# A change to a kernel

A Trainium2 kernel in raw Bass. Each change is traced through the code before it is run; then its result is given, and at the end why.

## The inputs

From the reference program:

~~~python
kernel_name = 'mk_seq_preln_d1_jaxref_r4_6e9f82'
~~~

The reference program's inputs, by name, type and shape:

~~~text
L0_attn_u: float32 [4, 2048, 256]
L0_attn_W_in: float32 [1024, 256]
L0_attn_b_in: float32 [1024]
L0_attn_W_x: float32 [48, 512]
L0_attn_b_x: float32 [48]
L0_attn_W_dt: float32 [512, 16]
L0_attn_b_dt: float32 [512]
L0_attn_A_log: float32 [512, 16]
L0_attn_D: float32 [512]
L0_attn_W_out: float32 [256, 512]
L0_attn_b_out: float32 [256]
L0_ffn_Wg: float32 [4, 256]
L0_ffn_bg: float32 [4]
L0_ffn_Wi: float32 [1024, 256]
L0_ffn_Wo: float32 [256, 1024]
L0_ffn_A: float32 [4, 4, 256]
L0_ffn_B: float32 [4, 1024, 4]
~~~

## The kernel

This version passes the check below. Parts that the changes do not touch are left out, as marked.

~~~python
from contextlib import ExitStack
import concourse.bass as bass
from concourse import mybir
F32 = mybir.dt.float32
F32R = mybir.dt.float32r
ALU = mybir.AluOpType
ACT = mybir.ActivationFunctionType
AX = mybir.AxisListType.X
P = 128
BATCH, SEQ, D = 4, 2048, 256
DI, NS, RANK = 512, 16, 16
FF, NE, LR = 1024, 4, 4
T = 512
NC = BATCH * SEQ // T
TT = T // P
KD = D // P
M = DI // P
J = P // 32
KG = NS // 4
STEPS = M * KG
UNITS = STEPS * J
NF = FF // P
# ... lines 23 to 302 left out
def split_table(table):
    rows = [[[x.strip() for x in part.split(",") if x.strip()] for part in row.split("|")] for row in table]
    return [row + [[]] * (J - len(row)) for row in rows]
SIDE = {"pe": split_table(PE_SIDE), "act": split_table(ACT_SIDE), "dve": split_table(DVE_SIDE),
        "pool": split_table(POOL_SIDE), "sp": split_table(SP_SIDE)}
LAST = {"pe": split_table(PE_LAST), "act": split_table(ACT_LAST), "dve": split_table(DVE_LAST),
        "pool": split_table(POOL_LAST), "sp": split_table(SP_LAST)}
END = {"pe": split_table(PE_END), "act": split_table(ACT_END), "dve": split_table(DVE_END),
       "pool": split_table(POOL_END), "sp": split_table(SP_END)}
AHEAD = {"pre": 1, "main": 0, "post": -1, "late": -2}
LN1 = ["N0 pre", "N1 pre", "O1 pre"]
FIRST = dict(SIDE, dve=[[LN1] + [[]] * (J - 1)] + [[[x for x in part if x not in LN1] for part in row]
                                                   for row in SIDE["dve"][1:]],
             pool=[[[x for x in part if x not in ("O1 pre", "V0 pre", "U0 pre")] for part in row] for row in SIDE["pool"]])
FIRST["act"] = [[[x for x in part if x not in ("D2 pre", "D3 pre")] for part in row] for row in SIDE["act"]]
LATER = {(1, 0): ["D2 main"], (1, 2): ["D3 main"], (2, 1): ["L1 main"]}
SECOND = dict(SIDE, act=[[[x for x in part if x != "L1 main"] + LATER.get((s, j), []) for j, part in enumerate(row)]
                         for s, row in enumerate(SIDE["act"])])
def tables(c):
    if isinstance(c, int) and c >= NC - 1:
        return LAST if c == NC - 1 else END
    return (FIRST if c < 0 else SECOND) if isinstance(c, int) and c <= 0 else SIDE
def parts_of(c):
    got = set()
    if 0 <= c < NC:
        got.add("main")
    if c + 1 < NC:
        got.add("pre")
    if 0 <= c - 1 < NC:
        got.add("post")
    if 0 <= c - 2 < NC:
        got.add("late")
    return got
def bank_jobs(c):
    for s, row in enumerate(tables(c)["pe"]):
        for j, part in enumerate(row):
            for x in part:
                name, when = x.split()
                if c == NC and when == "post":
                    if name[0] in "FJ":
                        continue
                    name = {"Y": "F", "Z": "J"}.get(name[0], name[0]) + name[1]
                if name[0] in BANK_JOBS and name != "C1":
                    yield name, when, J * s + j
def freed_at(c, name, when):
    letter = name[0]
    if letter == "F":
        engine, by = "dve" if c == NC and when == "post" else "act", name
    elif letter == "K":
        engine, by = "dve", name
    elif letter == "C":
        engine, by = "act", "C1"
    elif letter == "E":
        engine, by = "dve", "S" + name[1]
    elif letter == "H":
        engine, by = "dve", f"H{LAST_H}"
    else:
        engine, by = "act", {"J": "S"}.get(letter, letter) + name[1]
    for s, row in enumerate(tables(c)[engine]):
        for j, part in enumerate(row):
            for x in part:
                if x[:2] == by and (c < NC - 1 or x.split()[1] == when):
                    return J * s + j + UNITS * (PHASE[x.split()[1]] - PHASE[when])
def assign_banks():
# ... lines 367 to 372 left out
    fills, count = {}, [0] * (BANKS + J + 1)
# ... lines 374 to 394 left out
def used(name, c, ahead):
    if isinstance(c, int):
# ... lines 397 to 401 left out
def block_program(nc, u, w_in, b_in, w_x, b_x, w_dt, b_dt, a_log, d_skip, w_out, b_out, w_ga, b_g, w_i, w_o,
                  lora_b, ident_in, nsum_in, tri_in, out):
    with ExitStack() as ctx:
        def sb(name, shape, dt=F32):
            return ctx.enter_context(nc.sbuf_tensor(name, shape, dt))
        def sem(name):
            return ctx.enter_context(nc.semaphore(name))
        bc_dram = nc.dram_tensor("bc_scratch", (2, NS, T), F32, kind="Internal").ap()
        rep_dram = nc.dram_tensor("rep_scratch", (2, M, P, T), F32, kind="Internal").ap()
# ... lines 411 to 418 left out
        ident = sb("ident", [P, P])
# ... lines 420 to 432 left out
        xin = sb("xin", [P, TT, D])
        xn_t = [sb(f"xn_t{i}", [P, KD, T]) for i in range(2)]
        x_t = [sb(f"x_t{i}", [P, M, T]) for i in range(2)]
        dbc = sb("dbc", [P, T])
        dt_st = sb("dt_st", [P, T], F32R)
        z_dt = sb("z_dt", [P, 2, T])
        e_dt = sb("e_dt", [P, 2, T])
# ... lines 440 to 443 left out
        b_rep = sb("b_rep", [P, KG, T])
        c_rep = sb("c_rep", [P, KG, T])
        dt_rep = [sb(f"dt_rep{i}", [P, J, T]) for i in range(2)]
        dx_rep = [sb(f"dx_rep{i}", [P, J, T]) for i in range(2)]
        hs = [sb(f"hs{i}", [P, J, T]) for i in range(4)]
# ... lines 449 to 459 left out
        st1 = sb("st1", [P, TT, 6])
        mv1 = sb("mv1", [P, TT, 2])
        rs1 = sb("rs1", [P, TT])
        nt1 = sb("nt1", [P, TT])
# ... lines 464 to 481 left out
        decay = ctx.enter_context(nc.psum_tensor("decay", [P, J, T], F32))
        y_ps = ctx.enter_context(nc.psum_tensor("y_ps", [P, T], F32))
        banks = [ctx.enter_context(nc.psum_tensor(f"bank{i}", [P, 512], F32)) for i in range(BANKS)]
        banks += [decay[:, j, :] for j in range(J)] + [y_ps]
        filled = [sem(f"filled{i}") for i in range(len(banks))]
        freed = [sem(f"freed{i}") for i in range(len(banks))]
        (w_first, w_later, zeroed, a_ready, raw_rounded, weights_split, xin_loaded, ln1_part, ln1_root, ln1_newton, xn_ready,
         dt_hi, exp_dt, log_dt, delta_ready, dx_ready, bc_stored, ln2_var, ln1_halved,
         ln2_halved) = (sem(n) for n in (
            "w_first", "w_later", "zeroed", "a_ready", "raw_rounded", "weights_split", "xin_loaded", "ln1_part", "ln1_root",
            "ln1_newton", "xn_ready", "dt_hi", "exp_dt", "log_dt", "delta_ready", "dx_ready",
            "bc_stored", "ln2_var", "ln1_halved", "ln2_halved"))
        rep_stored = [sem(f"rep_stored{m}") for m in range(M)]
        dt_loaded = [sem(f"dt_loaded{i}") for i in range(2)]
        dx_loaded = [sem(f"dx_loaded{i}") for i in range(2)]
        b_loaded = [sem(f"b_loaded{k}") for k in range(KG)]
        c_loaded = [sem(f"c_loaded{k}") for k in range(KG)]
        (decay_ready, input_ready, scan_done, state_kept, prod_vector, prod_pool, nsum_done, gated_ready,
         bound_z, exp_z, log_z, sig_ready) = (sem(n) for n in (
            "decay_ready", "input_ready", "scan_done", "state_kept", "prod_vector", "prod_pool", "nsum_done",
            "gated_ready", "bound_z", "exp_z", "log_z", "sig_ready"))
        (xr_loaded, ln2_part, ln2_root, ln2_newton, x2_ready, router, router_exp, r1_ready,
         z2_ready) = (sem(n) for n in (
            "xr_loaded", "ln2_part", "ln2_root", "ln2_newton", "x2_ready", "router", "router_exp",
            "r1_ready", "z2_ready"))
        sp_turn, dve_turn, last_sums = sem("sp_turn"), sem("dve_turn"), sem("last_sums")
        skip_ready, bound_ready = sem("skip_ready"), sem("bound_ready")
        mask_step, second_step, weight_step = sem("mask_step"), sem("second_step"), sem("weight_step")
        weights_ready = sem("weights_ready")
# ... lines 511 to 516 stand in the diff
            return len(V_PAIRS) * c + V_PAIRS.index((s, h)) + 1
        def pool_products(c, s):
            return len(POOL_STEPS) * c + POOL_STEPS.index(s) + 1
        out_stored = [sem(f"out_stored{t}") for t in range(TT)]
        block = ctx.enter_context(nc.Block())
        def at_least(eng, s, value):
            if not (isinstance(value, int) and value <= 0):
# ... lines 524 to 526 left out
        def is_last(q):
            return isinstance(q, int) and q == NC - 1
# ... lines 529 to 534 left out
        def wait_read(eng, c, when, letter, numbers, own=None):
            latest = {}
            for n in numbers:
                b, count = used(f"{letter}{n}", c, AHEAD[when])
                order = used(f"{letter}{n}", c if isinstance(c, int) else LOOP_FROM, AHEAD[when])[1]
# ... lines 540 to 544 left out
        def sweep(eng, body):
            for c in range(-1, LOOP_FROM):
                body(c, c % BATCH, parts_of(c))
            with eng.Fori(0, (LOOP_TO - LOOP_FROM) // BATCH) as turn:
                for off in range(BATCH):
                    body(turn * BATCH + (LOOP_FROM + off), (LOOP_FROM + off) % BATCH, parts_of(LOOP_FROM))
# ... lines 551 to 556 left out
        def newton(eng, g, i, q):
            rs, nt, nw, root, steps, halved = ((rs1, nt1, nw1, ln1_root, ln1_newton, ln1_halved) if i == 1
# ... lines 559 to 561 left out
            g.tensor_tensor(nw[:, 1], nw[:, 0], nw[:, 3], ALU.mult).then_inc(steps, 1)
            eng.wait_ge(steps, NEWTON_STEPS * q + 1)
            g.tensor_tensor(nw[:, 2], nw[:, 1], consts[:, 1], ALU.add).then_inc(steps, 1)
            eng.wait_ge(steps, NEWTON_STEPS * q + 2)
            g.tensor_tensor(rs[:], rs[:], nw[:, 2], ALU.mult).then_inc(steps, 1)
            eng.wait_ge(steps, NEWTON_STEPS * q + 3)
            g.tensor_tensor(nt[:], nw[:, 4], rs[:], ALU.mult).then_inc(steps, 1)
        raw_lora = hs[2][:].rearrange("p a t -> p (a t)").rearrange("p (a t) -> p a t", a=2)
        raw_b_out = hs[3][:, 0, 0:D]
        first_loads = ((w_in_sb[:], w_in), (ident[:], ident_in), (b_in_sb[:], b_in), (high_z[:], b_in[:, M:2 * M]),
                       (w_x_sb[:], w_x), (b_x_sb[:], b_x), (hs[1][:, 0, :], w_dt), (b_dt_sb[:], b_dt),
                       (a_sb[:], a_log), (d_sb[:], d_skip), (nsum[:], nsum_in))
        later_loads = ((raw_lora, lora_b), (w_out_sb[:], w_out), (w_ga_sb[:], w_ga), (tri[:], tri_in),
                       (b_g_sb[:], b_g), (raw_b_out, b_out), (w_i_sb[:], w_i), (w_o_sb[:], w_o))
        def wait_first(eng):
            eng.wait_ge(w_first, 16 * len(first_loads))
        def wait_later(eng):
# ... lines 579 to 585 stand in the diff
                sp.dma_start(dst, src).then_inc(w_later, 16)
            def load_rep(c, m):
                for kind, dst, loaded in ((1, dx_rep, dx_loaded), (0, dt_rep, dt_loaded)):
                    for n in range(4):
                        sp.dma_start(dst[m % 2][32 * n:32 * n + 32, :, :],
                                     rep_dram[kind, m].rearrange("(j d) t -> d j t", j=J)).then_inc(loaded[m % 2], 16)
            def load_bc(which, k):
                dst, s = ((b_rep, b_loaded), (c_rep, c_loaded))[which]
                for n in range(4):
                    sp.dma_start(dst[32 * n:32 * n + 32, k, :],
                                 bc_dram[which, 4 * k + n:4 * k + n + 1, :].to_broadcast([32, T])).then_inc(s[k], 16)
            def waits(*needs):
                for s_, at in needs:
                    at_least(sp, s_, at)
                    if not isinstance(at, int):
                        sp.sem_inc(sp_turn, 1)
            def filled_by(name, c, ahead):
                b, count = used(name, c, ahead)
                return filled[b], count
            def read_by(name, c, ahead):
                b, count = used(name, c, ahead)
                return freed[b], count
            def store_rep(c, pair):
                back = [(loaded[i], 128 * c - (64 if pair == 0 else 0)) for loaded in (dt_loaded, dx_loaded) for i in range(2)]
                waits(*back, (delta_ready, 2 * c + pair + 1), (dx_ready, 2 * c + pair + 1))
                for i in (1, 0) if isinstance(c, int) and c == 0 and pair == 0 else range(2):
                    for kind, src in ((1, z_dt), (0, e_dt)):
                        sp.dma_start(rep_dram[kind, 2 * pair + i], src[:, i, :]).then_inc(rep_stored[2 * pair + i], 16)
            def chunk_rows(dram, c):
                return dram[bass.ds(c, 1)]
            def store_out(t, when, job, c, par):
                dst = chunk_rows(out, chunk_of(c, when))
                waits(read_by(f"K{t}", c, AHEAD[when]), (out_stored[t], 16 * chunk_of(c, when)))
                sp.dma_start(dst[:, t * P:(t + 1) * P, :].rearrange("o p d -> p (o d)"),
                             x1[odd_of(par, when)][:, t, :]).then_inc(out_stored[t], 16)
            def body(c, par, parts):
                def past(m):
                    return (decay_ready, UNITS * c + KG * J * m), (input_ready, STEPS * c + KG * m)
# ... lines 624 to 627 left out
                for s in range(STEPS):
# ... lines 629 to 636 left out
                    if "pre" in parts and s == 2 and (not isinstance(c, int) or c + 2 < NC):
                        src = chunk_rows(u, c + 2)
                        waits(filled_by("A1", c, 1))
                        sp.dma_start(xin[:], src.rearrange("o (t p) d -> p (o t) d", p=P)).then_inc(xin_loaded, 16)
                    if "main" in parts and s == 4:
                        store_rep(c, 1)
                    for _, t, when, job in side("sp", c, s, 0, parts):
                        store_out(t, when, job, c, par)
                    if "pre" in parts and s == 8:
                        back = [(x[kk], 64 * (c + 1)) for kk in range(KG) for x in (b_loaded, c_loaded)]
                        waits(read_by("C0", c, 1), *back)
                        sp.dma_start(bc_dram[0], dbc[16:32, :]).then_inc(bc_stored, 16)
                        sp.dma_start(bc_dram[1], dbc[48:64, :]).then_inc(bc_stored, 16)
                    if "main" in parts and s == 11:
                        src = chunk_rows(u, c)
                        if "post" in parts:
                            waits(filled_by("G1", c, -1))
                        sp.dma_start(xr[:], src.rearrange("o (t p) d -> p (o t) d", p=P)).then_inc(xr_loaded, 16)
# ... lines 655 to 658 left out
                    if "main" in parts and "pre" in parts and s >= 12:
                        if s == 12:
                            waits((bc_stored, 32 * (c + 2)))
                        waits((input_ready, STEPS * c + s + 1))
# ... lines 663 to 673 left out
            sweep(sp, body)
            for t in range(TT):
                sp.wait_ge(out_stored[t], 16 * NC)
        @block.tensor
        def _(pe):
            def warm(turns):
                for _ in range(turns):
# ... lines 681 to 695 stand in the diff
            def wait_scans(b):
                if b < BANKS + J:
                    h = (b - BANKS) // 2
                    pe.wait_ge(prod_vector, vector_products(NC - 1, STEPS - 1, h))
# ... lines 700 to 702 left out
            def job_pe(letter, i, when, job, c, par):
                q, odd = chunk_of(c, when), odd_of(par, when)
                if letter == "C" and i == 1:
                    if isinstance(c, int) and c < 0:
# ... lines 707 to 711 left out
                if letter == "S":
                    t, half = divmod(i, 2)
                    pe.wait_ge(r1_ready, NP * q + i + 1)
                    pe.matmul(banks[used(f"J{i}", c, AHEAD[when])[0]][:], low_t[64:128, t * P:(t + 1) * P],
# ... lines 716 to 718 left out
                early = {"Y": "F", "Z": "J"}.get(letter)
# ... lines 720 to 729 left out
                if letter in "AG":
                    pe.wait_ge(xn_ready if letter == "A" else x2_ready, TT * (q + 1))
                    src = xin if letter == "A" else xr
                    for t in range(TT):
                        mm = pe.transpose(ps[:, t * P:(t + 1) * P], src[:, t, i * P:(i + 1) * P], ident[:])
                elif letter in "BE":
# ... lines 736 to 738 left out
                    for k in range(KD):
                        mm = pe.matmul(ps[:], w_in_sb[:, k, col:col + P], xn_t[odd][:, k, :], start=k == 0, stop=k == KD - 1)
                elif letter == "C":
                    for k in range(M):
                        needs("B", k)
                        mm = pe.matmul(ps[:], w_x_sb[:, k, :], x_t[odd][:, k, :], start=k == 0, stop=k == M - 1)
                elif letter == "D":
                    needs("C", 0)
                    mm = pe.matmul(ps[:], w_dt_st[:, i * P:(i + 1) * P], dt_st[:], start=True, stop=True)
                    if isinstance(c, int) and c < 0 and i == 1:
                        mm.then_inc(filled[b], 1)
# ... lines 750 to 752 left out
                elif letter in "YF":
                    ks = range(M) if not is_last(q) else range(M - 1) if letter == "Y" else range(M - 1, M)
                    if not is_last(q):
                        if i == 0:
                            pe.wait_ge(xr_loaded, 16 * (q + 1))
                        pe.matmul(ps[:, cols], ident[:], xr[:, i, :], start=True, stop=False)
# ... lines 759 to 764 left out
                    mm = pe.matmul(ps[:, cols], ones[:], b_out_st[:], start=False, stop=True, skip_group_check=is_last(q))
                elif letter == "H":
                    w = NE + NE * LR
                    needs("G", 0, 1)
                    for t in range(TT):
                        for k in range(KD):
                            mm = pe.matmul(ps[:, t * w:(t + 1) * w], x2_t[odd][:, k, t * P:(t + 1) * P], w_ga_sb[:, k, :],
                                           start=k == 0, stop=k == KD - 1)
                elif letter == "I":
                    needs("H", 0)
                    for t in range(TT):
                        mm = pe.transpose(ps[:, t * P:(t + 1) * P], pk[:, t].rearrange("p a b c d -> p (a b c d)"), ident[:])
                elif letter in "ZJ":
                    t, half = divmod(i, 2)
                    cols = slice(half * 512, (half + 1) * 512)
                    if letter == "J" and i == 0:
# ... lines 781 to 789 left out
                    mm = pe.matmul(ps[:], low_t[0:64, t * P:(t + 1) * P], lora_st[0:64, cols], start=False, stop=True,
                                   skip_group_check=is_last(q))
                elif letter == "T":
                    if is_last(q):
                        pe.wait_ge(last_sums, i + 1)
                        for f in range(4):
                            mm = pe.transpose(ps[:, f * P:(f + 1) * P], r1[i % 2][:, f * P:(f + 1) * P], ident[:])
                    else:
                        wait_read(pe, c, when, "J", [i], own=b)
                        for f in range(4):
                            for r in (r1, r2):
                                mm = pe.matmul(ps[:, f * P:(f + 1) * P], r[i % 2][:, f * P:(f + 1) * P], ident[:],
                                               start=r is r1, stop=r is r2, is_transpose=True)
                elif letter == "K":
                    needs("T", 2 * i, 2 * i + 1)
                    for f in range(NF):
                        mm = pe.matmul(ps[:, 0:D], r_t[:, f, :], w_o_sb[:, f, :], start=f == 0, stop=f == NF - 1)
# ... lines 807 to 812 stand in the diff
                    pe.wait_ge(prod_vector, vector_products(c, s, 0))
                    pe.wait_ge(prod_pool, pool_products(c, s))
                else:
                    pe.wait_ge(prod_vector, vector_products(c, s, 1))
                for j in range(J):
                    mm = pe.matmul(y_ps[32 * j:32 * j + 32, :], nsum[:], hs[s % 4][:, j, :], start=k == 0,
                                   stop=k == KG - 1, skip_group_check=True)
                mm.then_inc(nsum_done, 1)
                if k == 1:
                    pe.matmul(y_ps[:], skip[:, m, :], x_t[odd][:, m, :], start=False, stop=False, skip_group_check=True)
            def body(c, par, parts):
                if isinstance(c, int) and c == 0:
# ... lines 825 to 838 left out
        def _(act):
            nc.scalar.preload_act_table_set("natural_log_exp_and_others")
            act.wait_ge(zeroed, 1)
            def rates():
                nc.scalar.activation(a_sb[:], a_sb[:], ACT.Exp).then_inc(a_ready, 1)
                act.wait_ge(a_ready, 1)
                nc.scalar.mul(a_sb[:], a_sb[:], -1.0).then_inc(a_ready, 1)
                act.wait_ge(a_ready, 2)
            def first_block():
                wait_read(act, -1, "pre", "D", (0,))
# ... lines 849 to 858 stand in the diff
                    at_least(act, filled[b], count)
            def job_act(letter, i, when, job, c, par):
                q, odd = chunk_of(c, when), odd_of(par, when)
                big = not isinstance(q, int)
                if letter == "A":
                    if i == 0 and isinstance(c, int) and c < 0:
                        wait_first(act)
# ... lines 866 to 871 stand in the diff
                    nc.scalar.activation(x_t[odd][:, i, :], ps[:], ACT.Identity, bias=b_in_sb[:, i:i + 1]).then_inc(free, 1)
                elif letter == "F":
                    at_least(act, out_stored[i], 16 * (q - 1))
                    ps, free = wait_filled(act, job[:2], c, when)
                    nc.scalar.activation(x1[odd][:, i, :], ps[:, 0:D], ACT.Identity, accum_out=sum2[:, i:i + 1]).then_inc(free, 1)
                elif letter == "P":
# ... lines 878 to 880 left out
                    else:
                        if i == 1:
                            act.wait_ge(ln2_mean, q + 1)
                        for t in (2 * i - 2, 2 * i - 1):
                            last = nc.scalar.activation(xr[:, t, :], x1[odd][:, t, :], ACT.Square, bias=nw2[:, 4, t:t + 1],
                                                        accum_out=sq2[:, t:t + 1])
                        last.then_inc(ln2_var, 1)
# ... lines 888 to 893 left out
                    at_least(act, bc_stored, 32 * q)
                    ps, _ = wait_filled(act, job[:2], c, when)
                    nc.scalar.activation(dbc[:], ps[:], ACT.Identity, bias=b_x_sb[:, 0:1])
                    nc.scalar.activation(dt_st[:], ps[:], ACT.Identity, bias=b_x_sb[:, 0:1]).then_inc(dt_hi, 1)
# ... lines 898 to 904 stand in the diff
                    if isinstance(q, int) and q == 0 and i == 0:
                        first_block()
                elif letter == "L":
                    wait_read(act, c, when, "D", (2 * i, 2 * i + 1))
                    both = slice(1 if isinstance(q, int) and q == 0 and i == 0 else 0, 2)
                    nc.scalar.activation(e_dt[:, both, :], e_dt[:, both, :], ACT.Exp, scale=-1.0).then_inc(exp_dt, 1)
                elif letter == "M":
# ... lines 912 to 920 stand in the diff
                    if i == 0:
                        at_least(act, gated_ready, M * q)
                    else:
                        wait_read(act, c, when, "E", (i - 1,))
# ... lines 925 to 935 left out
                elif letter == "R":
                    mv, rs, nw, root, halved = (mv1, rs1, nw1, ln1_root, ln1_halved) if i == 1 else (mv2, rs2, nw2, ln2_root, ln2_halved)
                    var, over = mv[:, :, 1], 1.0
                    if i == 1:
                        act.wait_ge(ln1_part, 2 * (q + 1))
# ... lines 941 to 950 left out
                    nc.scalar.activation(rs[:], rs[:], ACT.Exp, scale=-0.5).then_inc(root, 1)
                    act.wait_ge(root, 3 * q + 2)
                    nc.scalar.activation(nw[:, 0], rs[:], ACT.Square).then_inc(root, 1)
                elif letter in "OQ":
# ... lines 955 to 960 stand in the diff
                    ps, free = wait_filled(act, job[:2], c, when)
                    nc.scalar.copy(x2_t[odd][:, i, :], ps[:]).then_inc(free, 1)
                elif letter == "X":
                    act.wait_ge(router, q + 1)
# ... lines 965 to 969 left out
                elif letter == "J":
# ... lines 971 to 975 left out
                elif letter == "S":
                    act.wait_ge(z2_ready, NP * q + i + 1)
                    b, _ = used(f"J{i}", c, AHEAD[when])
                    nc.scalar.activation(r2[i % 2][:], banks[b][:], ACT.Relu,
                                         scale=wgt[odd][:, 1, i // 2:i // 2 + 1]).then_inc(freed[b], 1)
                elif letter == "T":
                    wait_moved(f"K{(i // 2 - 1) % TT}", i, job, c, when)
                    ps, free = wait_filled(act, job[:2], c, when)
                    nc.scalar.copy(r_t[:, 4 * (i % 2):4 * (i % 2) + 4, :].rearrange("p f t -> p (f t)"), ps[:]).then_inc(free, 1)
            def body(c, par, parts):
                for s in range(STEPS):
                    m, k = divmod(s, KG)
                    for j in range(J):
                        if j in (0, 2) and s >= 1 and "main" in parts:
                            keep_state(c, par % BATCH, s - 1, j // 2)
# ... lines 991 to 1006 stand in the diff
                    act.wait_ge(scan_done, UNITS * c + J * (s + 1))
                    last = hs[s % 4][:, js, T - 1]
                else:
                    act.wait_ge(prod_vector, vector_products(c, s, h))
                    last = decay[:, js, T - 1]
                nc.scalar.copy(state[:, b, J * s + 2 * h:J * s + 2 * h + 2], last).then_inc(state_kept, 1)
            sweep(act, body)
        @block.vector
        def _(dve):
# ... lines 1016 to 1020 left out
            def split_weights(st, raw, done):
                v.tensor_copy(st[:], raw).then_inc(raw_rounded, 1)
                dve.wait_ge(raw_rounded, done)
                for lo in (32, 96):
                    last = v.tensor_tensor(st[lo:lo + 32], raw[lo:lo + 32], st[lo:lo + 32].bitcast(F32), ALU.subtract)
                last.then_inc(weights_split, 1)
            def spread_skip():
                v.tensor_scalar(high_z[:], high_z[:], BOUND, None, ALU.add).then_inc(bound_ready, 1)
                for m in range(M):
                    last = v.tensor_scalar(skip[:, m, :], ident[:], d_sb[:, m:m + 1], None, ALU.mult)
                last.then_inc(skip_ready, 1)
            def split_lora(st, raw, done):
                for choice in range(2):
                    half = slice(64 * choice, 64 * choice + 64)
                    last = v.tensor_copy(st[half], raw[half, choice])
                last.then_inc(raw_rounded, 1)
                dve.wait_ge(raw_rounded, done)
                for choice in range(2):
                    rest = slice(64 * choice + 32, 64 * choice + 64)
                    last = v.tensor_tensor(st[rest], raw[rest, choice], st[rest].bitcast(F32), ALU.subtract)
                last.then_inc(weights_split, 1)
# ... lines 1042 to 1047 stand in the diff
                    dve.sem_inc(dve_turn, 1)
                    for t in range(TT):
                        last = v.bn_aggr(mv[:, t, :], st[:, t, :])
                last.then_inc(part, 1)
# ... lines 1052 to 1059 stand in the diff
                        wait_read(dve, c, when, "F", range(TT))
                    stats(i, x1[odd], st2, mv2, ln2_part, 0)
                elif letter == "S":
                    dve.wait_ge(sig_ready, M * q + i + 1)
                    at_least(dve, gated_ready, M * q + i)
                    b, _ = used(f"E{i}", c, AHEAD[when])
                    v.scalar_tensor_tensor(out=silu[:], in0=banks[b][:], scalar=b_in_sb[:, M + i:M + i + 1], in1=e_gate[:],
                                           op0=ALU.add, op1=ALU.mult).then_inc(freed[b], 1)
                elif letter == "Y":
                    wait_read(dve, c, when, "E", (i,))
                    dve.wait_ge(nsum_done, STEPS * q + KG * (i + 1))
                    v.tensor_tensor(gated[odd][:, i, :], y_ps[:], silu[:], ALU.mult).then_inc(gated_ready, 1)
                elif letter == "F":
# ... lines 1073 to 1077 left out
                    v.tensor_tensor(x1[odd][:, i, :], ps[:, cols], xr[:, i, :], ALU.add).then_inc(free, 1)
                elif letter == "K":
                    ps, free = wait_filled(dve, job[:2], c, when)
                    v.tensor_tensor(x1[odd][:, i, :], ps[:, 0:D], x1[odd][:, i, :], ALU.add).then_inc(free, 1)
                elif letter == "H":
                    route(i, c, when, q)
                elif letter == "M":
                    weigh_choices(i, q, odd)
                elif letter == "R":
                    wait_read(dve, c, when, "J", (i,))
# ... lines 1088 to 1093 stand in the diff
                z = ps[:, 0:TT * w].rearrange("p (t w) -> p t w", t=TT)
                low = z[:, :, NE:].rearrange("p t (e r) -> p t e r", e=NE)
                lgp = ps[:, 80:96].rearrange("p (t e) -> p t e", t=TT)
                gtp = ps[:, 96:160].rearrange("p (t e f) -> p t e f", t=TT, e=NE)
                eqp = ps[:, 160:224].rearrange("p (t e f) -> p t e f", t=TT, e=NE)
# ... lines 1099 to 1101 left out
                if i == 0:
                    dve.wait_ge(filled[b], count)
                    v.tensor_tensor(lg[:], z[:, :, 0:NE], b_g_sb[:], ALU.add)
                    last = v.tensor_tensor(lgp, z[:, :, 0:NE], b_g_sb[:], ALU.add)
                else:
                    dve.wait_ge(mask_step, LAST_H * q + i)
                if i == 1:
                    v.tensor_reduce(mx[:], lg[:], AX, ALU.max)
                    v.tensor_tensor(gtp, lgp.unsqueeze(2).to_broadcast([P, TT, NE, NE]),
                                    lg[:].unsqueeze(3).to_broadcast([P, TT, NE, NE]), ALU.is_gt)
                    last = v.tensor_tensor(eqp, lgp.unsqueeze(2).to_broadcast([P, TT, NE, NE]),
                                           lg[:].unsqueeze(3).to_broadcast([P, TT, NE, NE]), ALU.is_equal)
                elif i == 2:
                    v.tensor_tensor(lm[:, :, 0:NE], lgp, mx[:].unsqueeze(2).to_broadcast([P, TT, NE]), ALU.subtract)
                    last = v.tensor_tensor(eq[:], eqp, tri[:], ALU.mult)
                elif i == 3:
                    last = v.tensor_tensor(gt[:], gtp, eq[:], ALU.add)
                elif i == 4:
                    last = v.tensor_reduce(rank, gt[:], AX, ALU.add)
                elif i == 5:
                    for a in range(2):
                        last = v.tensor_scalar(sel[:, a], rank, float(a), None, ALU.is_equal)
                elif i == 6:
                    v.tensor_tensor(own2[:], lgp, sel[:, 1], ALU.mult)
                    v.scalar_tensor_tensor(out=change[:], in0=rank, scalar=1.0, in1=sel[:, 0], op0=ALU.is_equal,
                                           op1=ALU.subtract)
                    last = v.tensor_tensor(msk[:, :, 0], low, sel[:, 0].unsqueeze(3).to_broadcast([P, TT, NE, LR]), ALU.mult)
                elif i == 7:
                    v.tensor_reduce(second, own2[:], AX, ALU.add)
                    last = v.tensor_tensor(msk[:, :, 1], low, change[:].unsqueeze(3).to_broadcast([P, TT, NE, LR]), ALU.mult)
                elif i >= 8:
# ... lines 1133 to 1135 left out
                    if i == 8:
                        v.tensor_tensor(lm[:, :, NE], second, mx[:], ALU.subtract).then_inc(router, 1)
                        last = v.tensor_copy(parts_[:, :, :, 0].bitcast(F32R), flat.unsqueeze(2).to_broadcast(both))
                    else:
                        last = v.tensor_tensor(parts_[:, :, :, 1], flat.unsqueeze(2).to_broadcast(both), parts_[:, :, :, 0],
                                               ALU.subtract)
                last.then_inc(freed[b] if i == LAST_H else mask_step, 1)
            def weigh_choices(i, q, odd):
                if i == 0:
                    dve.wait_ge(router_exp, q + 1)
                    v.tensor_reduce(sm[:], pexp[:, :, 0:NE], AX, ALU.add).then_inc(weight_step, 1)
# ... lines 1147 to 1149 left out
            def times_c(c, s, h):
# ... lines 1151 to 1153 left out
                dve.wait_ge(scan_done, UNITS * c + J * s + 2 * h + 2)
                if s < KG and h == 0:
                    dve.wait_ge(c_loaded[k], 64 * (c + 1))
                v.tensor_tensor(hs[s % 4][:, js, :], decay[:, js, :], c_rep[:, k, :].unsqueeze(1).to_broadcast([P, 2, T]),
# ... lines 1158 to 1165 stand in the diff
                kept = j >= 2 and s in POOL_STEPS
                n = J * s + j
# ... lines 1168 to 1186 stand in the diff
                        wait_first(dve)
                        v.tensor_scalar(neg_id[:], ident[:], -1.0, None, ALU.mult)
                        split_weights(w_dt_st, hs[1][:, 0, :], 1)
                        spread_skip()
                        wait_later(dve)
                        v.tensor_scalar(ones[:], ident[:], 0.0, 1.0, ALU.mult, ALU.add)
                        split_weights(b_out_st, raw_b_out, 2)
                        split_lora(lora_st, raw_lora, 3)
                    for j in range(J):
# ... lines 1196 to 1199 left out
                            elif j == 2:
                                times_c(c, s, 0)
                        if j == 0 and s == 0 and "post" in parts:
                            times_c(c - 1, STEPS - 1, 1)
# ... lines 1204 to 1209 stand in the diff
        def _(pool):
            def job_pool(letter, i, when, job, c, par):
                q, odd = chunk_of(c, when), odd_of(par, when)
                g = nc.gpsimd
                if letter == "U":
                    pool.wait_ge(delta_ready, 2 * q + i + 1)
                    g.tensor_tensor(z_dt[:], e_dt[:], x_t[odd][:, 2 * i:2 * i + 2, :], ALU.mult).then_inc(dx_ready, 1)
                elif letter == "O":
                    newton(pool, g, i, q)
                elif letter == "W":
                    pool.wait_ge(second_step, q + 1)
                    g.tensor_tensor(wgt[odd][:, 1], pexp[:, :, NE], wgt[odd][:, 0], ALU.mult).then_inc(weights_ready, 1)
                elif letter == "V":
                    pool.wait_ge(log_dt, 2 * q + i + 1)
# ... lines 1224 to 1233 stand in the diff
            def times_c(c, s):
                if s not in POOL_STEPS:
                    return
                k = s % KG
                pool.wait_ge(scan_done, UNITS * c + J * (s + 1))
# ... lines 1239 to 1241 left out
                nc.gpsimd.tensor_tensor(hs[s % 4][:, 2:4, :], hs[s % 4][:, 2:4, :],
                                        c_rep[:, k, :].unsqueeze(1).to_broadcast([P, 2, T]), ALU.mult).then_inc(prod_pool, 1)
            def body(c, par, parts):
                for s in range(STEPS):
# ... lines 1246 to 1251 left out
                            times_c(c, s - 1)
                    if s == 0 and "post" in parts:
                        times_c(c - 1, STEPS - 1)
                    for job in side("pool", c, s, 0, parts):
# ... lines 1256 to 1262 stand in the diff
    import numpy as _np
    import concourse.bacc as _bacc
    from concourse import mybir as _mybir
    from concourse.bass_utils import run_bass_kernel_spmd as _run
# ... lines 1267 to 1286 left out
    a_log = x["L0_attn_A_log"].reshape(M, J, 32, KG, 4).transpose(4, 2, 0, 3, 1).reshape(P, UNITS)
# ... lines 1288 to 1296 left out
    for name, a in arrays.items():
        ins[f"in_{name}"] = _np.ascontiguousarray(a)
        args[name] = nc.dram_tensor(f"in_{name}", a.shape, _mybir.dt.from_np(a.dtype), kind="ExternalInput").ap()
    out = nc.dram_tensor("out_x", (NC, T, D), _mybir.dt.from_np(_np.dtype(f32)), kind="ExternalOutput").ap()
# ... lines 1301 to 1304 left out
~~~

## The check

Each version is built for the chip and then run in the instruction-level simulator with its race detector on. The run must end, and the outputs must be finite and agree with the reference within bounds. A version can fail by a data race, a semaphore race, a deadlock, NaN or inf, wrong values, a read of memory that it has not written, or a refusal by the build. The simulator fills memory that was never written with NaN and refuses most reads of bytes that still belong to an earlier tile.

## Change 1, to the kernel above

~~~diff
--- before.py
+++ after.py
@@ -511,6 +511,7 @@
         ln2_mean, dt_rest = sem("ln2_mean"), sem("dt_rest")
         first_exp, first_log, first_delta, first_dx, first_filled, first_input = (sem(n) for n in (
             "first_exp", "first_log", "first_delta", "first_dx", "first_filled", "first_input"))
+        xin_first, first_spread, first_kept = sem("xin_first"), sem("first_spread"), sem("first_kept")
         WARM = 14
         NEWTON_STEPS = 4
         def vector_products(c, s, h):
@@ -579,7 +580,9 @@
             eng.wait_ge(w_later, 16 * len(later_loads))
         @block.sync
         def _(sp):
-            sp.dma_start(xin[:], u[0].rearrange("(t p) d -> p t d", p=P)).then_inc(xin_loaded, 16)
+            rows = u[0].rearrange("(t p) d -> p t d", p=P)
+            sp.dma_start(xin[:, 0:2, :], rows[:, 0:2, :]).then_inc(xin_first, 16)
+            sp.dma_start(xin[:, 2:4, :], rows[:, 2:4, :]).then_inc(xin_loaded, 16)
             for dst, src in first_loads:
                 sp.dma_start(dst, src).then_inc(w_first, 16)
             for dst, src in later_loads:
@@ -681,15 +684,20 @@
                     pe.matmul(y_ps[:, 0:256], state[:].rearrange("p b n -> p (b n)")[:, 0:P],
                               state[:].rearrange("p b n -> p (b n)"), start=True, stop=True)
             def spread_first():
-                for kind, ready, src in ((0, first_delta, e_dt), (1, first_dx, z_dt)):
-                    pe.wait_ge(ready, 1)
-                    for j in range(J):
-                        if kind == 1:
-                            pe.wait_ge(dt_loaded[0], 16 * (j + 1))
-                        for n in range(4):
-                            mm = pe.matmul(decay[32 * n:32 * n + 32, j, :], ident[:, 32 * j:32 * j + 32], src[:, 0, :],
-                                           start=True, stop=True)
-                        mm.then_inc(first_filled, 1)
+                def spread(dst, src, j):
+                    for n in range(4):
+                        mm = pe.matmul(dst[32 * n:32 * n + 32, :], ident[:, 32 * j:32 * j + 32], src[:, 0, :],
+                                       start=True, stop=True)
+                    return mm
+                pe.wait_ge(first_delta, 1)
+                for j in range(J):
+                    spread(decay[:, j, :], e_dt, j).then_inc(first_filled, 1)
+                    if j == 0:
+                        pe.wait_ge(first_dx, 1)
+                    else:
+                        pe.wait_ge(first_input, j)
+                        pe.wait_ge(dx_loaded[0], 16 * j)
+                    spread(y_ps[:], z_dt, j).then_inc(first_spread, 1)
             pe.wait_ge(zeroed, 1)
             warm(WARM)
             wait_first(pe)
@@ -807,6 +815,8 @@
                 mm.then_inc(filled[b], 1)
             def sum_states(c, s, odd):
                 m, k = divmod(s, KG)
+                if isinstance(c, int) and c == 0 and s == 0:
+                    pe.wait_ge(dx_loaded[0], 64)
                 if k == 0:
                     at_least(pe, gated_ready, M * c + m)
                 if s in POOL_STEPS:
@@ -849,10 +859,13 @@
                 nc.scalar.activation(e_dt[:, 0, :], e_dt[:, 0, :], ACT.Exp, scale=-1.0).then_inc(first_exp, 1)
                 act.wait_ge(first_exp, 1)
                 nc.scalar.activation(e_dt[:, 0, :], e_dt[:, 0, :], ACT.Ln, bias=1.0).then_inc(first_log, 1)
-            def keep_first():
-                for j in range(J):
-                    act.wait_ge(first_filled, j + 1)
-                    nc.scalar.copy(dt_rep[0][:, j, :], decay[:, j, :]).then_inc(dt_loaded[0], 16)
+            def keep_first(j):
+                act.wait_ge(first_filled, j + 1)
+                nc.scalar.copy(dt_rep[0][:, j, :], decay[:, j, :]).then_inc(first_kept, 1)
+                act.wait_ge(first_kept, j + 1)
+            def keep_dx(j):
+                act.wait_ge(first_input, j + 1)
+                nc.scalar.copy(dx_rep[0][:, j, :], y_ps[:]).then_inc(dx_loaded[0], 16)
             def wait_moved(name, i, job, c, when):
                 b, count = used(name, c, AHEAD[when] - (i < 2))
                 if b != used(job[:2], c, AHEAD[when])[0]:
@@ -866,6 +879,8 @@
                     ps, free = wait_filled(act, job[:2], c, when)
                     nc.scalar.copy(xn_t[odd][:, i, :], ps[:]).then_inc(free, 1)
                 elif letter == "B":
+                    if i == 0 and isinstance(c, int) and c < 0:
+                        rates()
                     at_least(act, gated_ready, M * (q - 2) + i + 1 if big or q >= 2 else 0)
                     at_least(act, dx_ready, 2 * (q - 1) if big or q >= 2 else 0)
                     ps, free = wait_filled(act, job[:2], c, when)
@@ -898,7 +913,7 @@
                 elif letter == "D":
                     at_least(act, rep_stored[(i + 2) % M], 32 * (q + i // 2))
                     if isinstance(q, int) and q == 0 and i == 2:
-                        act.wait_ge(first_filled, 2 * J)
+                        act.wait_ge(first_spread, J)
                     ps, free = wait_filled(act, job[:2], c, when)
                     nc.scalar.activation(z_dt[:, i % 2, :], ps[:], ACT.Relu, bias=b_dt_sb[:, i:i + 1])
                     nc.scalar.activation(e_dt[:, i % 2, :], ps[:], ACT.Abs, bias=b_dt_sb[:, i:i + 1]).then_inc(free, 1)
@@ -912,9 +927,6 @@
                     act.wait_ge(exp_dt, 2 * q + i + 1)
                     both = slice(1 if isinstance(q, int) and q == 0 and i == 0 else 0, 2)
                     nc.scalar.activation(e_dt[:, both, :], e_dt[:, both, :], ACT.Ln, bias=1.0).then_inc(log_dt, 1)
-                    if isinstance(q, int) and q == 0 and i == 0:
-                        keep_first()
-                        rates()
                 elif letter == "E":
                     if i == 0:
                         act.wait_ge(bound_ready, 1)
@@ -955,6 +967,8 @@
                     src, dst, rs, nt, newton, done = ((xin, xin, rs1, nt1, ln1_newton, xn_ready) if letter == "O"
                                                       else (x1[odd], xr, rs2, nt2, ln2_newton, x2_ready))
                     act.wait_ge(newton, NEWTON_STEPS * (q + 1))
+                    if letter == "O" and i >= 2 and isinstance(q, int) and q == 0:
+                        return
                     nc.scalar.activation(dst[:, i, :], src[:, i, :], ACT.Identity, scale=rs[:, i:i + 1],
                                          bias=nt[:, i:i + 1]).then_inc(done, 1)
                 elif letter == "G":
@@ -991,16 +1005,21 @@
                         if j in (0, 2) and s == 0 and "post" in parts:
                             keep_state(c - 1, (par - 1) % BATCH, STEPS - 1, j // 2)
                         if "main" in parts:
-                            if j == 0 and k == 0:
+                            first = isinstance(c, int) and c == 0 and s == 0
+                            if j == 0 and k == 0 and not first:
                                 act.wait_ge(dt_loaded[m % 2], 128 * c + 64 * (m // 2 + 1))
-                            if isinstance(c, int) and c == 0 and s == 0:
-                                act.wait_ge(dx_loaded[0], 16 * (j + 1))
+                            if first:
+                                keep_first(j)
                             if j in (0, 2):
                                 at_least(act, state_kept, 2 * (STEPS * c + s) - 1 + j // 2)
                             nc.scalar.activation(decay[:, j, :], dt_rep[m % 2][:, j, :], ACT.Exp,
                                                  scale=a_sb[:, J * s + j:J * s + j + 1]).then_inc(decay_ready, 1)
+                            if first:
+                                keep_dx(j)
                         for job in side("act", c, s, j, parts):
                             job_act(*job, c, par)
+                if isinstance(c, int) and c < 0:
+                    act.sem_inc(dt_loaded[0], 64)
             def keep_state(c, b, s, h):
                 js = slice(2 * h, 2 * h + 2)
                 if h == 1 and s in POOL_STEPS:
@@ -1042,6 +1061,8 @@
             def stats(i, src, st, mv, part, turn):
                 if i == 0:
                     for t in range(TT):
+                        if part is ln1_part and isinstance(turn, int) and turn == 0 and t == 2:
+                            dve.wait_ge(xin_loaded, 16)
                         last = v.bn_stats(st[:, t, :], src[:, t, :])
                 else:
                     dve.wait_ge(part, 2 * turn + 1)
@@ -1052,8 +1073,13 @@
             def job_dve(letter, i, when, job, c, par):
                 q, odd = chunk_of(c, when), odd_of(par, when)
                 if letter == "N":
+                    if isinstance(q, int) and q == 1:
+                        return
                     if i == 0:
-                        dve.wait_ge(xin_loaded, 16 * (q + 1))
+                        if isinstance(q, int) and q == 0:
+                            dve.wait_ge(xin_first, 16)
+                        else:
+                            dve.wait_ge(xin_loaded, 16 * (q + 1))
                     stats(i, xin, st1, mv1, ln1_part, q)
                 elif letter == "P":
                     if i == 0:
@@ -1088,6 +1114,11 @@
                     v.tensor_tensor(r1[i % 2][:], r1[i % 2][:], r2[i % 2][:], ALU.add).then_inc(last_sums, 1)
                 elif letter == "O":
                     newton(dve, v, i, q)
+                    if i == 1:
+                        dve.wait_ge(ln1_newton, NEWTON_STEPS)
+                        for t in (2, 3):
+                            v.tensor_scalar(xin[:, t, :], xin[:, t, :], rs1[:, t:t + 1], nt1[:, t:t + 1], ALU.mult,
+                                            ALU.add).then_inc(xn_ready, 1)
             def route(i, c, when, q):
                 b, count = used("H0", c, AHEAD[when])
                 ps, w = banks[b], NE + NE * LR
@@ -1158,8 +1189,7 @@
                                 ALU.mult).then_inc(prod_vector, 1)
             def scan(c, b, s, j):
                 if isinstance(c, int) and c == 0 and s == 0:
-                    if j in (0, 2):
-                        dve.wait_ge(first_input, 1 + j // 2)
+                    first_product(j)
                 elif j == 0:
                     dve.wait_ge(input_ready, STEPS * c + s + 1)
                 dve.wait_ge(decay_ready, UNITS * c + J * s + j + 1)
@@ -1168,19 +1198,17 @@
                 v.tensor_tensor_scan(hs[s % 4][:, j, :] if kept else decay[:, j, :], decay[:, j, :], hs[s % 4][:, j, :],
                                      state[:, b, n:n + 1], ALU.mult, ALU.add).then_inc(scan_done, 1)
             def first_step():
-                for m, log, delta, dx in ((0, first_log, first_delta, first_dx), (1, log_dt, delta_ready, dx_ready)):
-                    dve.wait_ge(log, 1)
-                    v.tensor_tensor(e_dt[:, m, :], e_dt[:, m, :], z_dt[:, m, :], ALU.add).then_inc(delta, 1)
-                    dve.wait_ge(delta, 1)
-                    v.tensor_tensor(z_dt[:, m, :], e_dt[:, m, :], x_t[0][:, m, :], ALU.mult).then_inc(dx, 1)
-                dve.wait_ge(b_loaded[0], 64)
-                for h in range(2):
-                    for j in (2 * h, 2 * h + 1):
-                        dve.wait_ge(first_filled, J + j + 1)
-                        v.tensor_copy(dx_rep[0][:, j, :], decay[:, j, :]).then_inc(dx_loaded[0], 16)
-                    dve.wait_ge(dx_loaded[0], 32 * (h + 1))
-                    v.tensor_tensor(hs[0][:, 2 * h:2 * h + 2, :], dx_rep[0][:, 2 * h:2 * h + 2, :],
-                                    b_rep[:, 0, :].unsqueeze(1).to_broadcast([P, 2, T]), ALU.mult).then_inc(first_input, 1)
+                dve.wait_ge(first_log, 1)
+                v.tensor_tensor(e_dt[:, 0, :], e_dt[:, 0, :], z_dt[:, 0, :], ALU.add).then_inc(first_delta, 1)
+                dve.wait_ge(first_delta, 1)
+                v.tensor_tensor(z_dt[:, 0, :], e_dt[:, 0, :], x_t[0][:, 0, :], ALU.mult).then_inc(first_dx, 1)
+            def first_product(j):
+                if j == 0:
+                    dve.wait_ge(b_loaded[0], 64)
+                dve.wait_ge(first_spread, j + 1)
+                last = v.tensor_tensor(hs[0][:, j, :], y_ps[:], b_rep[:, 0, :], ALU.mult)
+                last.then_inc(first_input, 1)
+                dve.wait_ge(first_input, j + 1)
             def body(c, par, parts):
                 for s in range(STEPS):
                     if "main" not in parts and "pre" in parts and s == 2:
@@ -1204,6 +1232,9 @@
                         for job in side("dve", c, s, j, parts):
                             job_dve(*job, c, par)
                 if "main" not in parts and "pre" in parts:
+                    dve.wait_ge(xin_loaded, 32)
+                    stats(0, xin, st1, mv1, ln1_part, 1)
+                    stats(1, xin, st1, mv1, ln1_part, 1)
                     first_step()
             sweep(dve, body)
         @block.gpsimd
@@ -1224,10 +1255,17 @@
                     g.tensor_tensor(e_dt[:], e_dt[:], z_dt[:], ALU.add).then_inc(delta_ready, 1)
             def times_b(c, par, s):
                 m, k = divmod(s, KG)
-                if k == 0 or (isinstance(c, int) and c == 0 and s == 1):
+                first = isinstance(c, int) and c == 0 and s == 1
+                if k == 0:
                     pool.wait_ge(dx_loaded[m % 2], 128 * c + 64 * (m // 2 + 1))
                 if m == 0:
                     pool.wait_ge(b_loaded[k], 64 * (c + 1))
+                if first:
+                    for j in range(J):
+                        pool.wait_ge(dx_loaded[0], 16 * (j + 1))
+                        last = nc.gpsimd.tensor_tensor(hs[1][:, j, :], dx_rep[0][:, j, :], b_rep[:, 1, :], ALU.mult)
+                    last.then_inc(input_ready, 1)
+                    return
                 at_least(pool, nsum_done, STEPS * c + s - 3)
                 nc.gpsimd.tensor_tensor(hs[s % 4][:], dx_rep[m % 2][:], b_rep[:, k, :].unsqueeze(1).to_broadcast([P, J, T]),
                                         ALU.mult).then_inc(input_ready, 1)
@@ -1256,7 +1294,10 @@
                         job_pool(*job, c, par)
                 if "main" not in parts and "pre" in parts:
                     pool.wait_ge(weights_split, 3)
-                    pool.wait_ge(first_input, 2)
+                    pool.wait_ge(log_dt, 1)
+                    nc.gpsimd.tensor_tensor(e_dt[:, 1, :], e_dt[:, 1, :], z_dt[:, 1, :], ALU.add).then_inc(delta_ready, 1)
+                    pool.wait_ge(delta_ready, 1)
+                    nc.gpsimd.tensor_tensor(z_dt[:, 1, :], e_dt[:, 1, :], x_t[0][:, 1, :], ALU.mult).then_inc(dx_ready, 1)
                     pool.sem_inc(input_ready, 1)
             sweep(pool, body)
 def kernel(**inputs):
~~~

### Trace

1. Hunks in order.
- New semaphores `xin_first`, `first_spread`, `first_kept`.
- SP splits the first load of `xin` into rows 0:2 (`xin_first`) and 2:4 (`xin_loaded`).
- PE `spread_first` interleaves `decay[:, j]` (from `e_dt`) with `y_ps` (from `z_dt`). It waits on `first_input` and `dx_loaded[0]`.
- `sum_states` adds a wait for `dx_loaded[0]` at 64.
- ACT `keep_first(j)` and `keep_dx(j)` copy into `dt_rep[0]` and `dx_rep[0]`.
- ACT `rates()` moves to B0. D2 waits on `first_spread`. The calls after the Ln go.
- ACT O2 and O3 of chunk 0 return early. The main body calls the new copies. `sem_inc(dt_loaded[0], 64)` is added.
- DVE `stats` waits mid-loop. N for chunk 1 moves to the end of the body for c = -1. O1 normalises `xin` rows 2 and 3.
- DVE `scan`, `first_step` and `first_product`: the m = 1 half and the `dx_rep` copies leave DVE.
- Pool `times_b` at c = 0, s = 1 goes per j. The tail for c = -1 now computes pair member 1 of `e_dt` and `z_dt`.

2. `xin`, chunk 0. DVE waits `xin_first` 16, and at t == 2 `xin_loaded` 16. Could the 16 come from the chunk 1 load? That load sits behind `waits(filled_by("A1", c, 1))`, and A waits `xn_ready` at 4, which follows the statistics. So 16 can only be the second half, and 32 is the chunk 1 load.

3. `xn_ready`. ACT now gives 2 (i = 0, 1) and DVE gives 2 (t = 2, 3), so PE's `TT * (q + 1)` = 4 is exact. DVE reads `rs1` and `nt1` after `dve.wait_ge(ln1_newton, NEWTON_STEPS)`, and `newton` increments four times. Operands are fp32 SBUF with `[P, 1]` pointer scalars of one dtype, which is legal on VectorE. Slices 0, 1 and 2, 3 do not overlap.

4. Chunk 1 statistics at the end of c = -1. `ln1_part` goes 2 to 3 to 4, and `stats(1)` waits `2*turn+1` = 3. In body c = 0, N has q = 1 and returns, so nothing is counted twice. ACT R for chunk 1 waits `ln1_part` at 4, which follows DVE's reads of `rs1` and `nt1`. DVE's wait for `xin_loaded` 32 depends on A1, already enabled by DVE's own O1, so the printed lines show no cycle there.

5. `spread_first`, by hand. j = 0: `decay[0]` gives `first_filled` 1, then `first_dx`, then `y_ps` gives `first_spread` 1. ACT copies `decay[0]`, waits `first_kept` 1, writes Exp into the same bank and increments `decay_ready` to 1. DVE waits `first_spread` 1, multiplies from `y_ps`, and `first_input` becomes 1. ACT then copies `y_ps` to `dx_rep[0][:, 0]`, and `dx_loaded[0]` is 16.
j = 1: PE fills `decay[1]`, waits `first_input` 1 and `dx_loaded[0]` 16, and refills `y_ps`. j = 3: it waits 3 and 48. Could PE, DVE and ACT meet in the `y_ps` bank? No: ACT's read follows DVE's through `first_input`, and PE's refill follows both. PSUM collision is closed.

6. Could side work at c = 0, s = 0 on ACT or DVE wait on PE jobs queued behind `spread_first`? The tables are left out, so nothing printed decides it. D2 and D3 stand in row 1, and D2 waits `first_spread` 4, after PE's last read of `z_dt[:, 0]`.

7. `dx_loaded[0]` and `dt_loaded[0]`. ACT supplies 4 * 16 = 64 to the first, and `sem_inc` supplies 64 to the second, so the next DMA fill reaches 128 as `128 * c + 64 * (m // 2 + 1)` expects for m = 2. Pool's s = 1 waits 16, 32, 48, 64 before each slice of `dx_rep[0]`. `sum_states` waits 64 before overwriting `y_ps`, so both readers are past. `rates()` in B0 follows A0's `wait_first`, before the first Exp that reads `a_sb`.

8. Removed first-step signalling. The old loop ran on DVE: `first_delta` and `first_dx` for member 0, then `delta_ready` and `dx_ready` for member 1. A waiter at `delta_ready` 1 and `dx_ready` 1 therefore also had DVE's earlier writes of member 0 behind it. Who now raises those counts for chunk 0, pair 0? `FIRST` drops V0 and U0 from Pool, and the new Pool tail raises them:
`pool.wait_ge(log_dt, 1)`, then `e_dt[:, 1, :]` with `delta_ready`, then `z_dt[:, 1, :]` with `dx_ready`.
Member 0 is still written by DVE, with `.then_inc(first_delta, 1)` and `.then_inc(first_dx, 1)`.

9. Who reads member 0? `store_rep(0, 0)` runs `for i in (1, 0)` and sends `src[:, i, :]` of `z_dt` and `e_dt` to `rep_dram`. Its waits are `back` (128*0 - 64 = -64, skipped by `at_least`), `(delta_ready, 1)` and `(dx_ready, 1)`. Neither `first_delta` nor `first_dx` is among them.

10. Does Pool pass DVE's order along? Its tail waits `weights_split` 3, which DVE signals at s == 2 of c = -1, before `first_step`. It waits `log_dt` 1, which ACT raises after its own Ln; ACT's `first_block` ends with `first_log`, which DVE waits on, the opposite direction. The removed `pool.wait_ge(first_input, 2)` was Pool's tie to DVE's late work. DVE's `first_step` now also follows a wait for the chunk 1 load and eight statistics instructions, so it can be late relative to Pool.
The Trainium skill's architecture page says engines run in parallel and synchronise only through semaphores. DVE's writes of `e_dt[:, 0]` and `z_dt[:, 0]` are thus unordered with SP's DMA reads of the same bytes.

11. Could an SP wait elsewhere order it? The printed SP waits before s = 4 concern `A1`, `C0` and `bc_stored`, none after `first_step`. The call site of `store_rep(c, 0)` is in left-out lines; a further wait there is possible but not shown. On the likely timing DVE's two short operations finish first, so values may come out right, but a detector that follows semaphores sees no edge. ACT's D2 write is ordered behind the store by `rep_stored[0]` at 32, so that side holds.

12. Ranking: the unordered store of member 0 comes first and does not depend on the hidden tables. A cycle through side jobs in step 6 is only possible. The forecast is a data race on `e_dt[:, 0]` and `z_dt[:, 0]` between DVE's `first_step` and SP's `store_rep(0, 0)`.

Verdict before the run: it fails with a data race (chance of passing: 27 in 100).

### Result

The version failed with a data race.

~~~text
RaceCondition: Single-core race (core 0)
READ(z_dt) without proper synchronization with prior op WRITE(z_dt) which is DVE instruction #46, but this READ is only synchronized with DVE instructions through #36. The current op is SDMA packets on HWDGE queue of SP (qSPDynamicHW) engines 0,1,2,3,4,5,6,7,8,9,10,11,12,13,14,15 (#42 on engine 0).
Prior Instruction I-13373 : DVE TensorTensor wait:S[first_delta]>=1 out=[dt.float32@z_dt_set:[[1024, 128], [1, 512]]] in=[dt.float32@e_dt_set:[[1024, 128], [1, 512]], dt.float32@x_t0_set:[[2048, 128], [1, 512]]] op=AluOpType.mult  update:S[first_dx]++1
Current Instruction I-99 :  SP DMACopy out=[dt.float32@rep_scratch_set+262144:[[512, 128], [1, 512]]] in=[dt.float32@z_dt_set:[[1024, 128], [1, 512]]] queue=qSPDynamicHW mode=Copy oob_is_err=True cce_op=AluOpType.bypass single_packet=False ant_dge_precooked=True  update:S[rep_stored0]+=16
~~~

## Trying a fix

Steps 8 to 12 found this fault: the message pairs DVE #46, I-13373, raising `first_dx`, with SP's `z_dt` read I-99, synchronised only through DVE #36. SP needs `first_dx` at 1 before member 0; waiting there leaves Pool's member 1 free, and DVE's `first_delta` wait covers `e_dt`.

~~~diff
--- before.py
+++ after.py
@@ -613,4 +613,6 @@
                 waits(*back, (delta_ready, 2 * c + pair + 1), (dx_ready, 2 * c + pair + 1))
                 for i in (1, 0) if isinstance(c, int) and c == 0 and pair == 0 else range(2):
+                    if isinstance(c, int) and c == 0 and pair == 0 and i == 0:
+                        sp.wait_ge(first_dx, 1)
                     for kind, src in ((1, z_dt), (0, e_dt)):
                         sp.dma_start(rep_dram[kind, 2 * pair + i], src[:, i, :]).then_inc(rep_stored[2 * pair + i], 16)
~~~

The wait puts both DMA reads of member 0 behind DVE's add and product, and ACT's later D2 write stays behind `rep_stored[0]`. `first_dx` rises once, so 1 is exact. SP already issued the chunk 1 load before I-99, so DVE's wait for `xin_loaded` 32 should give no cycle. The main risk is another fault in the new `y_ps` handshake or in left-out side tables, which this early race could have hidden. Chance of passing: 77 in 100.

The patched version passed the check.

The run confirms that SP's member 0 copies in `store_rep(0, 0)` needed `first_dx`, and that nothing behind this race fails the check; the patched version was not run on a chip. The patch cures the fault. Member 1's copies stay ahead of the wait, but SP's member 0 copies and its later work are held until `first_dx`. A wait in Pool's tail before it raises `dx_ready` would be another place, but it would hold Pool and, through `dx_ready`, SP's copies of both members.

## Why change 1 failed

The deciding rule, from the Trainium skill's architecture page, is that engines run in parallel and synchronise only through semaphores. Before the change, DVE raised `delta_ready` and `dx_ready` for member 1 after it had written member 0, so its program order made the two counts cover both members. A chip could store stale bytes; whether the timing would expose it is unknown.

The trace in hindsight. The forecast was right. Steps 8 to 10 decided it.

Step 11 is false in saying the SP waits before s = 4 concern "`A1`, `C0` and `bc_stored`": the printed `bc_stored` wait needs "main" in parts and s >= 12, so it first comes at c = 0, s = 12, after that point. Its "none after `first_step`" also overlooks the `A1` wait at c = 0, s = 2. That fill needs `xn_ready` at 8, so ACT's O jobs for chunk 1, which ACT runs after `keep_dx(0)` and so after `first_step`. Since the message has SP behind DVE only through #36, the store stands before that wait.

Its "On the likely timing DVE's two short operations finish first" was a guess. Steps 6 and 11 also rested on left-out tables and the unprinted call of `store_rep(c, 0)`; the message settles that no hidden SP wait orders the pair. The cycle doubted in step 6 does not arise in the patched version's run.

To carry over. When half of a paired computation moves to another engine together with its completion semaphore, check each waiter on that semaphore for the other half, whose order came from the old engine's program order.
